# A change to a kernel

A Trainium2 kernel in raw Bass. Each change is traced through the code before it is run; then its result is given, and at the end why.

## The inputs

From the reference program:

~~~python
kernel_name = 'mk_decoder_postln_d2_seqx_r8_98fb0b'
~~~

The reference program's inputs, by name, type and shape:

~~~text
x: float32 [8, 128, 512]
ctx_4096: float32 [8, 128, 512]
mask_1x1xSxS2_ff0: float32 [1, 1, 128, 128]
L0_attn_w_down: float32 [128, 512]
L0_attn_b_down: float32 [128]
L0_attn_w_up: float32 [512, 128]
L0_attn_b_up: float32 [512]
L0_attn_gate1: float32 []
L0_attn_hy_in_w: float32 [552, 128]
L0_attn_hy_conv_w: float32 [288, 1, 7]
L0_attn_hy_conv_b: float32 [288]
L0_attn_hy_dt_bias: float32 [4]
L0_attn_hy_A_log: float32 [4]
L0_attn_hy_D: float32 [4]
L0_attn_hy_fcD_w: float32 [4, 256]
L0_attn_hy_norm_w: float32 [256]
L0_attn_hy_out_w: float32 [128, 256]
L0_xattn_Wq: float32 [1536, 512]
L0_xattn_Wk: float32 [384, 512]
L0_xattn_Wv: float32 [384, 512]
L0_xattn_Wo: float32 [512, 1536]
L0_ffn_gate_w: int32 [512, 1792]
L0_ffn_gate_z: int32 [4, 1792]
L0_ffn_gate_s: float32 [4, 1792]
L0_ffn_up_w: int32 [512, 1792]
L0_ffn_up_z: int32 [4, 1792]
L0_ffn_up_s: float32 [4, 1792]
L0_ffn_down_w: int32 [1792, 512]
L0_ffn_down_z: int32 [14, 512]
L0_ffn_down_s: float32 [14, 512]
L1_attn_w_qkv: float32 [1536, 512]
L1_attn_b_qkv: float32 [1536]
L1_attn_w_out: float32 [512, 512]
L1_attn_b_out: float32 [512]
L1_xattn_Wq: float32 [4096, 512]
L1_xattn_Wk: float32 [1024, 512]
L1_xattn_Wv: float32 [1024, 512]
L1_xattn_Wo: float32 [512, 4096]
L1_xattn_q_norm_w: float32 [128]
L1_xattn_k_norm_w: float32 [128]
L1_ffn_W: float32 [512, 512]
L1_ffn_b: float32 [512]
L1_ffn_A: float32 [8, 16, 512]
L1_ffn_B: float32 [8, 512, 16]
L1_ffn_router_W: float32 [8, 512]
L1_ffn_router_b: float32 [8]
~~~

## The kernel

This version passes the check below. Parts that the changes do not touch are left out, as marked.

~~~python
import math
from contextlib import ExitStack
import numpy as np
import concourse.bass as bass
from concourse import mybir
from concourse.alu_op_type import AluOpType as ALU
FP32 = mybir.dt.float32
F32R = mybir.dt.float32r
INT32 = mybir.dt.int32
ACT = mybir.ActivationFunctionType
AX = mybir.AxisListType.X
P = 128
B, S, D = 8, 128, 512
KC = D // P
TOK = B * S
HALF = 512
LN_EPS = 1e-5
def bc(ap, axis, shape):
    return ap.unsqueeze(axis).to_broadcast(shape)
# ... lines 20 to 23 left out
        self.xtok = sb("xtok", [P, B, D])
# ... lines 25 to 28 left out
        self.ident, self.ones = sb("ident", [P, P]), sb("ones", [P, P])
        self.minus_half = sb("minus_half", [P, 32])
# ... lines 31 to 33 left out
class Chain:
    def __init__(self, eng, sem, per=0, turn=0):
        self.eng, self.sem, self.base, self.n, self.per = eng, sem, turn * per, 0, per
    def step(self, ins):
        self.n += 1
        ins.then_inc(self.sem, 1)
        self.eng.wait_ge(self.sem, self.base + self.n)
    def end(self):
        assert self.n == self.per, (self.n, self.per)
# ... lines 43 to 67 left out
def norm_gpsimd(pool, m, s):
    pool.wait_ge(s["var"], 1)
    pool.tensor_tensor(m.rstd[:, :], m.var[:, :], m.minus_half[:, 0:B], ALU.pow).then_inc(s["rstd"], 1)
def norm_tensor(pe, m, s):
    for b in range(B):
        pe.wait_ge(s["x"], b + 1)
        if b >= 2:
            pe.wait_ge(s["lo"], b - 1)
        for c in range(KC):
            last = pe.transpose(m.norm_bank[b % 2][:, c * P:(c + 1) * P], m.xtok[:, b, c * P:(c + 1) * P], m.ident[:, :])
        last.then_inc(s["turned"], 1)
def norm_scalar(act, m, s):
    for b in range(B):
        act.wait_ge(s["turned"], b + 1)
        act.activation(m.xT_hi[:, :, b * P:(b + 1) * P], m.norm_bank[b % 2][:, :].rearrange("p (c n) -> p c n", c=KC),
                       ACT.Copy).then_inc(s["hi"], 1)
DM, DIN, DST, NH, HDIM, TAPS = 128, 256, 16, 4, 64, 7
CONV = DIN + 2 * DST
ZDT = DIN + 2 * NH
L = B
DIST = L - 1
LAYERS = 2
EXP_FLOOR = -200.0
A_LOG_CEIL = 84.0
def hydra_stage(nc, m, io, sem):
    with ExitStack() as ctx:
        def sb(name, shape, dt=FP32):
# ... lines 95 to 100 stand in the diff
        w_zdt = sb("w_zdt", [P, ZDT])
        w_xbc = sb("w_xbc", [P, CONV])
        taps = sb("taps", [P, TAPS, CONV])
        w_conv = sb("w_conv", [P, TAPS, CONV])
        conv_b = sb("conv_b", [P, CONV])
        dt_bias = sb("dt_bias", [P, NH])
        a_log = sb("a_log", [P, NH])
        d_skip = sb("d_skip", [P, NH])
        fcd = sb("fcd", [P, 2, NH])
        norm_w = sb("norm_w", [P, 2])
        w_out = sb("w_out", [P, 2, DM])
        w_up = sb("w_up", [P, D])
        b_up = sb("b_up", [P, D])
        gate = sb("gate", [P, 1])
# ... lines 115 to 120 stand in the diff
        dt_raw = sb("dt_raw", [P, L, 2, NH])
        dt = sb("dt", [P, 2, L, NH])
        sp = [sb(f"sp{i}", [P, L * 2 * NH]) for i in range(6)]
        neg_a = sb("neg_a", [P, NH])
        cb_prod = sb("cb_prod", [P, L, L, DST])
        cb = sb("cb", [P, L * L + L + 1])
# ... lines 127 to 155 stand in the diff
                sp_.dma_start(m.xtok[:, :, :], io["x"].rearrange("b s d -> s b d")).then_inc(ld["up"], 16)
                sp_.dma_start(w_up[:, :], io["w_upT"]).then_inc(ld["up"], 16)
                sp_.dma_start(b_up[:, :], io["b_up"].partition_broadcast(P)).then_inc(ld["up"], 16)
                sp_.wait_ge(s["mid"], 2)
                sp_.dma_start(xT0, io["ctxT"].rearrange("(c p) n -> p c n", p=P)).then_inc(ld["ctx"], 16)
                sp_.wait_ge(s["c_lo"], KC)
                for n, w in enumerate(("wk0", "wv0")):
                    width = KC * io[w].shape[1]
                    sp_.dma_start(m.pre[:, n * width:(n + 1) * width].rearrange("p (c n) -> p c n", c=KC),
                                  io[w].rearrange("(c p) n -> p c n", p=P)).then_inc(ld["kv"], 16)
# ... lines 166 to 171 stand in the diff
                pool.dma_start(a_log[:, :], io["a_log"].partition_broadcast(P)).then_inc(ld["small"], 16)
                pool.dma_start(d_skip[:, :], io["d_skip"].partition_broadcast(P)).then_inc(ld["small"], 16)
                pool.dma_start(gate[:, :], io["gate1"].partition_broadcast(P)).then_inc(ld["small"], 16)
                for c in range(2):
                    pool.dma_start(norm_w[:, c:c + 1], io["norm_w"][c * P:(c + 1) * P].rearrange("(p a) -> p a", a=1)).then_inc(ld["small"], 16)
                pool.dma_start(fcd[:, :, :], io["fcD_wT"].rearrange("(c p) n -> p c n", p=P)).then_inc(ld["small"], 16)
                pool.dma_start(w_out[:, :, :], io["out_wT"].rearrange("(c p) n -> p c n", p=P)).then_inc(ld["small"], 16)
                pool.memset(m.ident[:, :], 0.0).then_inc(s["ident"], 1)
                pool.wait_ge(s["ident"], 1)
                pool.affine_select(out=m.ident[:, :], in_=m.ident[:, :], compare_op=ALU.not_equal, fill=1.0, base=0,
                                   pattern=[[-1, P]], channel_multiplier=1).then_inc(s["ident"], 1)
                pool.memset(m.minus_half[:, :], -0.5).then_inc(s["consts"], 1)
                pool.memset(m.ones[:, :], 1.0).then_inc(s["consts"], 1)
                pool.wait_ge(ld["conv"], 16)
                pool.wait_ge(ld["in"], 48)
                pool.tensor_tensor(w_conv[:, :, :], taps[:, :, :], bc(w_xbc[:, :], 1, [P, TAPS, CONV]), ALU.mult).then_inc(s["wconv"], 1)
                pool.wait_ge(s["consts"], 2)
                pool.wait_ge(ld["ctx"], 16)
                for c in range(KC):
# ... lines 191 to 331 stand in the diff
                    ch.step(dve.tensor_tensor(z[:, :], z[:, :], e[:, :], ALU.mult))
                    ch.step(dve.tensor_tensor(z2[:, :], z[:, :], z[:, :], ALU.mult))
                    ch.step(dve.tensor_scalar(q[:, :], z2[:, :], 1.0 / 15, None, ALU.mult))
                    for n in (13, 11, 9, 7, 5, 3):
                        ch.step(dve.scalar_tensor_tensor(q[:, :], q[:, :], 1.0 / n, z2[:, :], ALU.add, ALU.mult))
                    ch.step(dve.scalar_tensor_tensor(q[:, :], q[:, :], 1.0, z[:, :], ALU.add, ALU.mult))
# ... lines 338 to 401 stand in the diff
    FEATS = G * HD
    KEYS = 2 * P
    UNITS = Q * B
    CTX_ITEMS = B + 2 * BLOCKS
    FILLS = UNITS
    PIECES_Q, PIECES_O = KC, BLOCKS
    STEPS = UNITS + 4
    with ExitStack() as ctx:
        def sb(name, shape, dt=FP32):
            return ctx.enter_context(nc.sbuf_tensor("xa0_" + name, shape, dt))
        def pb(name, n=HALF):
            return ctx.enter_context(nc.psum_tensor("xa0_" + name, [P, n], FP32))
        SLOT = KC * FEATS
        raw_k, raw_v = (m.pre[:, n * SLOT:(n + 1) * SLOT].rearrange("p (c n) -> p c n", c=KC) for n in range(2))
        raw_q = raw_k
        raw_o = m.pre[:, SLOT:2 * SLOT].rearrange("p (j n) -> p j n", j=BLOCKS)
        wide_hi, wide_lo = (sb(n, [P, 2, SLOT], F32R) for n in ("wide_hi", "wide_lo"))
        k_hi, k_lo, v_hi, v_lo = (w[:, n, :].rearrange("p (c n) -> p c n", c=KC) for n in range(2) for w in (wide_hi, wide_lo))
        q0_hi, q0_lo = (sb(n, [P, SLOT], F32R) for n in ("q_hi", "q_lo"))
        spare_hi, spare_lo = (x[:, 0:3, :].rearrange("p c n -> p (c n)") for x in (m.cT_hi, m.cT_lo))
        out_hi, out_lo = (x[:, 2 * TOK:2 * TOK + 2 * BLOCKS * P].rearrange("p (a n) -> p a n", a=2) for x in (spare_hi, spare_lo))
        kT = sb("kT", [P, BLOCKS, B, KEYS])
        v = sb("v", [P, B, 2, FEATS])
        qT = sb("qT", [P, 2, BLOCKS, 2 * P])
        prob = sb("prob", [P, 3, Q, KEYS])
        prT = sb("prT", [P, 2 * Q, P])
        peak, total, inv = (sb(n, [P, 3, Q]) for n in ("peak", "total", "inv"))
        score = pb("score", 4 * HALF)
# ... lines 430 to 443 left out
        def mixed(w, c):
# ... lines 445 to 451 left out
        with nc.Block() as block_:
            @block_.sync
            def _(sp):
                src = io["wq0"].rearrange("(c p) (g i n) -> p c g i n", p=P, g=G, i=Q)
# ... lines 456 to 521 left out
            def _(pe):
                def keys(out, x_hi, x_lo, j, h):
                    cols = slice(h * HALF, (h + 1) * HALF)
# ... lines 525 to 527 left out
                def values_of(out, x_hi, x_lo, b):
                    cols = slice(b * P, (b + 1) * P)
# ... lines 530 to 532 left out
                def queries(f, out):
                    p = f // 2
                    i, cols = p // 4, slice(p % 4 * 2 * P, (p % 4 + 1) * 2 * P)
# ... lines 536 to 607 left out
                def out_rows(u):
                    i = u // B
                    pe.wait_ge(s["out_lo"], u + 1)
                    pe.wait_ge(s["q"], min(u + 6, FILLS))
                    if u % B == 0:
                        pe.wait_ge(s["split_o"], PIECES_O * (i + 1))
                    if u:
                        pe.wait_ge(s["add"], u)
                    hi, lo = wo(i)
                    for j in range(BLOCKS):
                        cols = slice(j * P, (j + 1) * P)
                        last = three(pe, rows[:, :], out_hi[:, u % 2, cols], out_lo[:, u % 2, cols], hi[:, j, :], lo[:, j, :],
                                     j == 0, j == BLOCKS - 1)
                    last.then_inc(s["rows"], 1)
# ... lines 622 to 646 left out
            def _(act):
# ... lines 648 to 683 left out
                for t in range(STEPS):
# ... lines 685 to 693 left out
                    if t < UNITS:
# ... lines 695 to 697 left out
                        for r in range(G):
                            last = act.activation(prob[:, t % 3, r, :], score4[:, r, 0:KEYS], ACT.Exp, bias=peak[:, t % 3, r:r + 1],
                                                  accum_out=total[:, t % 3, r:r + 1])
# ... lines 701 to 735 left out
                        dve.tensor_tensor(m.xtok[:, b, :], m.xtok[:, b, :], rows[:, :], ALU.add).then_inc(s["add"], 1)
# ... lines 737 to 753 left out
def cross1_stage(nc, m, io, sem):
    G, HD, Q = 8, 128, 4
# ... lines 756 to 759 left out
    with ExitStack() as ctx:
        def sb(name, shape, dt=FP32):
            return ctx.enter_context(nc.sbuf_tensor("xa1_" + name, shape, dt))
        def pb(name):
            return ctx.enter_context(nc.psum_tensor("xa1_" + name, [P, HALF], FP32))
# ... lines 765 to 769 left out
        ssq, ms, rs = (sb(n, [P, Q + 1]) for n in ("ssq", "ms", "rs"))
# ... lines 771 to 777 left out
        qp, kvp, qt, kt, score, turn, mixed, rows = (pb(n) for n in ("qp", "kvp", "qt", "kt", "score", "turn", "mixed", "rows"))
# ... lines 779 to 783 left out
        with nc.Block() as block:
# ... lines 785 to 861 left out
            def _(pe):
                def project_kv(u):
                    g, b = u // B, u % B
                    cols = slice(b * P, (b + 1) * P)
# ... lines 866 to 876 left out
                def project_q(u):
                    g, b = u // B, u % B
                    cols = slice(b * P, (b + 1) * P)
# ... lines 880 to 921 left out
                def out_rows(u):
                    g = u // B
                    pe.wait_ge(s["out_lo"], u + 1)
                    if u % B == 0:
                        pe.wait_ge(s["split_o"], PIECES_O * (g + 1))
                    if u:
                        pe.wait_ge(s["add"], u)
                    for h in range(Q):
                        last = three(pe, rows[:, :], out_hi[:, u % 2, h, :], out_lo[:, u % 2, h, :],
                                     o_hi[:, g % 2, h, :], o_lo[:, g % 2, h, :], h == 0, h == Q - 1)
                    last.then_inc(s["rows"], 1)
# ... lines 933 to 968 left out
            def _(act):
# ... lines 970 to 975 left out
                for t in range(STEPS):
# ... lines 977 to 1013 left out
                    if 0 <= u < UNITS:
                        act.wait_ge(s["peak"], u + 1)
                        for h in range(Q):
                            last = act.activation(prob[:, u % 2, h, :], prob[:, u % 2, h, :], ACT.Exp, bias=peak[:, u % 2, h:h + 1],
                                                  accum_out=total[:, u % 2, h:h + 1])
# ... lines 1019 to 1044 left out
                        dve.tensor_tensor(m.xtok[:, b, :], m.xtok[:, b, :], rows[:, :], ALU.add).then_inc(s["add"], 1)
# ... lines 1046 to 1065 left out
                        dve.tensor_reduce(ssq[:, 0:Q], qn[:, :, :], AX, ALU.add).then_inc(s["ssq"], 1)
# ... lines 1067 to 1101 left out
MT = 2
TURNS = INNER // (MT * P)
WIDE = MT * P
TILES = INNER // P
def ffn_stage_inputs(sp, io, dest_q, dest_z, g, done):
    cols = slice(g * WIDE, (g + 1) * WIDE)
# ... lines 1108 to 1115 left out
def ffn0_stage(nc, m, io, sem):
    UNITS = 4 * TURNS
    RING = 6
    LAST = TURNS - 1
    with ExitStack() as ctx:
        def sb(name, shape, dt=FP32):
            return ctx.enter_context(nc.sbuf_tensor("ff_" + name, shape, dt))
        def pb(name):
            return ctx.enter_context(nc.psum_tensor("ff_" + name, [P, HALF], FP32))
# ... lines 1125 to 1139 left out
        mid, end, drain = {}, {}, []
# ... lines 1141 to 1214 left out
                def out_rows(g, b):
                    r = B * g + b
                    half = b // 4
                    pe.wait_ge(s["dn_lo"], MT * (g + 1))
                    pe.wait_ge(s["h_lo"], 4 * g + 2 * (half + 1))
                    if r >= 2:
                        pe.wait_ge(s["add"], r - 1)
                    for k in range(MT):
                        last = three(pe, rows[r % 2][:, :], h_hi[:, g % 2, k, b * P:(b + 1) * P], h_lo[:, g % 2, k, b * P:(b + 1) * P],
                                     dn_hi[:, g % 2, k, :], dn_lo[:, g % 2, k, :], k == 0, k == MT - 1)
                    last.then_inc(s["rows"], 1)
# ... lines 1226 to 1307 left out
                    dve.tensor_tensor(m.xtok[:, b, :], m.xtok[:, b, :], rows[r % 2][:, :], ALU.add).then_inc(s["add"], 1)
# ... lines 1309 to 1351 left out
AC = AH // HC
# ... lines 1353 to 1368 left out
        last = pe.transpose(bank[:, c * P:(c + 1) * P], m.xtok[:, b, c * P:(c + 1) * P], m.ident[:, :])
# ... lines 1370 to 1377 left out
def self_stage(nc, m, io, sem):
    UNITS = B * AC
    PAIR = 2 * P
    ROW = 32
    PADDED = AH * ROW
    STEPS = 4 * (B - 1) + 12
    SMALL = 3 * AC + 2
    with ExitStack() as ctx:
        def sb(name, shape, dt=FP32):
            return ctx.enter_context(nc.sbuf_tensor("sa_" + name, shape, dt))
        def pb(name, n=HALF):
            return ctx.enter_context(nc.psum_tensor("sa_" + name, [P, n], FP32))
# ... lines 1390 to 1395 left out
        KEYS = AC * 2 * PAIR
        kv = sb("kv", [P, 2, KEYS + 2 * PADDED])
# ... lines 1398 to 1405 left out
        bias = sb("bias", [P, 3, AC])
# ... lines 1407 to 1480 left out
                        pool.tensor_tensor(m.cT_lo[:, k, :], raw_c[:, k, :], raw(m.cT_hi[:, k, :]), ALU.subtract).then_inc(s["c_lo"], 1)
# ... lines 1482 to 1517 left out
                def out_rows(b):
                    pe.wait_ge(s["oT_lo"], AC * (b + 1))
                    pe.wait_ge(s["o_lo"], 1)
                    for c in range(AC):
                        last = three(pe, proj[:, :], oT_hi[:, b % 2, c, :], oT_lo[:, b % 2, c, :], wo_hi[:, c, :], wo_lo[:, c, :],
                                     c == 0, c == AC - 1)
                    last.then_inc(s["rows"], 1)
# ... lines 1525 to 1658 left out
                        dve.tensor_tensor(m.xtok[:, b, :], m.xtok[:, b, :], proj[:, :], ALU.add).then_inc(s["add"], 1)
# ... lines 1660 to 1687 left out
                        dve.tensor_copy(m.cT_hi[:, k, :], raw_c[:, k, :]).then_inc(s["c_hi"], 1)
# ... lines 1689 to 1692 left out
def lora_stage(nc, m, io, sem):
    with ExitStack() as ctx:
        def sb(name, shape, dt=FP32):
            return ctx.enter_context(nc.sbuf_tensor("lo_" + name, shape, dt))
        def pb(name):
            return ctx.enter_context(nc.psum_tensor("lo_" + name, [P, HALF], FP32))
# ... lines 1699 to 1701 left out
        bias = sb("bias", [P, D])
# ... lines 1703 to 1712 left out
        small = pb("small")
# ... lines 1714 to 1797 left out
                    dve.tensor_tensor(m.xtok[:, b, :], m.xtok[:, b, :], rows[b % 2][:, :], ALU.add).then_inc(s["add"], 1)
# ... lines 1799 to 1802 left out
def program(nc, io):
    with ExitStack() as ctx:
        def sb(name, shape, dt=FP32):
            return ctx.enter_context(nc.sbuf_tensor(name, shape, dt))
        m = Memory(sb)
        early = ctx.enter_context(ExitStack())
        m.pre = early.enter_context(nc.sbuf_tensor("pre", [P, KC * TOK], FP32))
# ... lines 1810 to 1814 left out
            def sem(name):
                used.append(nc.alloc_semaphore(name))
                return used[-1]
# ... lines 1818 to 1825 left out
    bias = slopes[:, None] * np.arange(1 - S, 1, dtype=np.float32)[None, :]
# ... lines 1827 to 1852 left out
    arrays, io = {}, {}
# ... lines 1854 to 1856 left out
        io[name] = tensor
# ... lines 1858 to 1861 left out
~~~

## The check

Each version is built for the chip and then run in the instruction-level simulator with its race detector on. The run must end, and the outputs must be finite and agree with the reference within bounds. A version can fail by a data race, a semaphore race, a deadlock, NaN or inf, wrong values, a read of memory that it has not written, or a refusal by the build. The simulator fills memory that was never written with NaN and refuses most reads of bytes that still belong to an earlier tile.

## Change 1, to the kernel above

~~~diff
--- before.py
+++ after.py
@@ -95,6 +95,7 @@
             return ctx.enter_context(nc.sbuf_tensor("hy_" + name, shape, dt))
         def pb(name, n=HALF):
             return ctx.enter_context(nc.psum_tensor("hy_" + name, [P, n], FP32))
+        PRODS, GATED = 3, 4
         xT0 = m.pre[:, :].rearrange("p (c n) -> p c n", c=KC)
         w_down = sb("w_down", [P, KC, DM])
         b_down = sb("b_down", [P, 1])
@@ -115,6 +116,7 @@
         mix = sb("mix", [P, 2])
         x_mid = sb("x_mid", [P, TOK])
         uT = sb("uT", [P, TOK])
+        u_tok = sb("u_tok", [P, 2, DM])
         z_act = sb("z_act", [P, L, DIN])
         xbc = sb("xbc", [P, L, CONV])
         xsT = sb("xsT", [P, 2, TOK])
@@ -127,29 +129,32 @@
         seg = sb("seg", [P, 2, DIST, L, NH])
         dec = sb("dec", [P, 2, DIST, L, NH])
         mixw = sb("mixw", [P, (L * L + L + 1) * NH])
-        prod = [sb(f"prod{i}", [P, L, DIN]) for i in range(2)]
-        yz = sb("yz", [P, L, DIN])
+        prod = [sb(f"prod{i}", [P, L, DIN]) for i in range(PRODS)]
+        yz = sb("yz", [P, GATED, DIN])
         junk = sb("junk", [P, DIN])
         ssq = sb("ssq", [P, L])
         msq = sb("msq", [P, L])
         rms = sb("rms", [P, L])
-        yT = sb("yT", [P, 2, TOK])
+        yT = sb("yT", [P, 2, 2, P])
         hm = sb("hm", [P, TOK])
         bank = [pb(f"bank{i}") for i in range(6)]
         skip_bank = pb("skip_bank", L * NH)
-        ld = {n: sem("hy_ld_" + n) for n in ("x", "gelu", "in", "conv", "small", "up", "ctx", "kv")}
+        ld = {n: sem("hy_ld_" + n) for n in ("x0", "x1", "gelu", "in", "conv", "small", "up", "ctx", "kv")}
         s = {n: sem("hy_" + n) for n in (
-            "ident", "consts", "mid", "mid_act", "u", "wconv", "alpha", "alpha_exp", "a_exp", "na", "z_mm",
+            "ident", "consts", "mid", "mid_act", "wconv", "w_out", "alpha", "alpha_exp", "a_exp", "na", "z_mm",
             "z_out", "c_mm", "c_out", "xbc", "xs_tr", "xs_T", "skip", "chain", "pool", "sp_in", "sp_exp",
-            "seg", "dec", "w_ok", "prod", "y_mm", "yz", "ssq", "msq", "rms", "yn", "y_tr", "y_T", "o_mm",
-            "mixed", "up_mm", "xres", "resid", "c_hi", "c_lo")}
+            "seg", "dec", "prod", "half", "y_mm", "yz", "ssq", "msq", "rms", "y_tr", "y_T", "o_mm", "o_out",
+            "u_tr", "u", "mixed", "up_mm", "xres", "resid", "c_hi", "c_lo")}
+        def token(t):
+            return slice(t * P, (t + 1) * P)
         with nc.Block() as block:
             @block.sync
             def _(sp_):
-                for c in range(KC):
-                    sp_.dma_start(xT0[:, c, :], io["xT"].rearrange("(c p) n -> p c n", p=P)[:, c, :]).then_inc(ld["x"], 16)
                 sp_.dma_start(w_down[:, :, :], io["w_downT"].rearrange("(c p) n -> p c n", p=P)).then_inc(ld["gelu"], 16)
                 sp_.dma_start(b_down[:, :], io["b_down"].rearrange("(p a) -> p a", a=1)).then_inc(ld["gelu"], 16)
+                for h in range(2):
+                    cols = slice(h * HALF, (h + 1) * HALF)
+                    sp_.dma_start(xT0[:, :, cols], io["xT"].rearrange("(c p) n -> p c n", p=P)[:, :, cols]).then_inc(ld[f"x{h}"], 16)
                 sp_.dma_start(w_zdt[:, 0:DIN], io["in_wT"][:, 0:DIN]).then_inc(ld["in"], 16)
                 sp_.dma_start(w_zdt[:, DIN:ZDT], io["in_wT"][:, DIN + CONV:DIN + CONV + 2 * NH]).then_inc(ld["in"], 16)
                 sp_.dma_start(w_xbc[:, :], io["in_wT"][:, DIN:DIN + CONV]).then_inc(ld["in"], 16)
@@ -166,6 +171,13 @@
                 sp_.wait_ge(ld["kv"], 32)
             @block.gpsimd
             def _(pool):
+                def halves(n, t):
+                    pool.wait_ge(s["prod"], n + 1)
+                    x = prod[n % PRODS]
+                    pool.tensor_tensor(x[:, 0:L // 2, :], x[:, 0:L // 2, :], x[:, L // 2:L, :], ALU.add).then_inc(s["half"], 1)
+                def root(n, t):
+                    pool.wait_ge(s["msq"], n + 1)
+                    pool.tensor_tensor(rms[:, t:t + 1], msq[:, t:t + 1], m.minus_half[:, 0:1], ALU.pow).then_inc(s["rms"], 1)
                 pool.dma_start(taps[:, :, :], io["conv_w"].partition_broadcast(P)).then_inc(ld["conv"], 16)
                 pool.dma_start(conv_b[:, :], io["conv_b"].partition_broadcast(P)).then_inc(ld["small"], 16)
                 pool.dma_start(dt_bias[:, :], io["dt_bias"].partition_broadcast(P)).then_inc(ld["small"], 16)
@@ -191,141 +203,188 @@
                     pool.tensor_tensor(m.cT_hi[:, c:c + 1, :], xT0[:, c:c + 1, :], bc(m.ones[:, 0:1], 2, [P, 1, TOK]), ALU.mult).then_inc(s["c_hi"], 1)
                     pool.wait_ge(s["c_hi"], c + 1)
                     pool.tensor_tensor(m.cT_lo[:, c, :], xT0[:, c, :], raw(m.cT_hi[:, c, :]), ALU.subtract).then_inc(s["c_lo"], 1)
-                with pool.Fori(0, LAYERS) as i:
-                    pool.wait_ge(s["msq"], i + 1)
-                    pool.tensor_tensor(rms[:, :], msq[:, :], m.minus_half[:, 0:L], ALU.pow).then_inc(s["rms"], 1)
+                for i in range(LAYERS):
+                    for t in range(L + 3):
+                        if t < L:
+                            halves(L * i + t, t)
+                        if t >= 3:
+                            root(L * i + t - 3, t - 3)
             @block.tensor
             def _(pe):
-                pe.wait_ge(ld["x"], 16 * KC)
+                def z_and_dt(i, t):
+                    u = uT if i else x_mid
+                    if i:
+                        pe.wait_ge(s["u"], L * i - 1 if t == 0 else L * i)
+                    else:
+                        pe.wait_ge(s["mid_act"], t // 4 + 1)
+                    if t >= 2:
+                        pe.wait_ge(s["z_out"], L * i + t - 1)
+                    pe.matmul(bank[t % 2][:, 0:ZDT], u[:, token(t)], w_zdt[:, :], start=True, stop=True).then_inc(s["z_mm"], 1)
+                def conv(i, t):
+                    u = uT if i else x_mid
+                    if t >= 4:
+                        pe.wait_ge(s["c_out"], L * i + t - 3)
+                    first = max(0, TAPS - 1 - t)
+                    for k in range(first, TAPS):
+                        last = pe.matmul(bank[2 + t % 4][:, 0:CONV], u[:, token(t - (TAPS - 1) + k)], w_conv[:, k, :],
+                                         start=k == first, stop=k == TAPS - 1)
+                    last.then_inc(s["c_mm"], 1)
+                def turn_xs(i, t):
+                    n = L * i + t
+                    pe.wait_ge(s["xbc"], n + 1)
+                    pe.wait_ge(s["z_out"], L * i + L)
+                    if t >= 2:
+                        pe.wait_ge(s["xs_T"], n - 1)
+                    for c in range(2):
+                        last = pe.transpose(bank[t % 2][:, c * P:(c + 1) * P], xbc[:, t, c * P:(c + 1) * P], m.ident[:, :])
+                    last.then_inc(s["xs_tr"], 1)
+                def skip(i, t):
+                    pe.wait_ge(s["xs_T"], L * i + t + 1)
+                    for c in range(2):
+                        last = pe.matmul(skip_bank[:, t * NH:(t + 1) * NH], xsT[:, c, token(t)], fcd[:, c, :], start=c == 0, stop=c == 1)
+                    last.then_inc(s["skip"], 1)
+                def mixed_sum(i, t):
+                    n = L * i + t
+                    pe.wait_ge(s["half"], n + 1)
+                    if t >= 2:
+                        pe.wait_ge(s["yz"], n - 1)
+                    for src in range(L // 2):
+                        last = pe.matmul(bank[2 + t % 2][:, 0:DIN], m.ident[:, :], prod[n % PRODS][:, src, :], start=src == 0, stop=src == L // 2 - 1)
+                    last.then_inc(s["y_mm"], 1)
+                def turn_y(i, t):
+                    n = L * i + t
+                    pe.wait_ge(s["yz"], n + 1)
+                    if t >= 2:
+                        pe.wait_ge(s["y_T"], n - 1)
+                    for c in range(2):
+                        last = pe.transpose(bank[4 + t % 2][:, c * P:(c + 1) * P], yz[:, t % GATED, c * P:(c + 1) * P], m.ident[:, :])
+                    last.then_inc(s["y_tr"], 1)
+                def project_out(i, t):
+                    n = L * i + t
+                    pe.wait_ge(s["y_T"], n + 1)
+                    if t >= 2:
+                        pe.wait_ge(s["u"], n - 1)
+                    for c in range(2):
+                        last = pe.matmul(bank[t % 2][:, 0:DM], yT[:, t % 2, c, :], w_out[:, c, :], start=c == 0, stop=c == 1)
+                    last.then_inc(s["o_mm"], 1)
+                def turn_u(i, t):
+                    n = L * i + t
+                    pe.wait_ge(s["o_out"], n + 1)
+                    pe.transpose(bank[t % 2][:, DM:2 * DM], u_tok[:, t % 2, :], m.ident[:, :]).then_inc(s["u_tr"], 1)
                 pe.wait_ge(ld["gelu"], 32)
                 for h in range(2):
+                    pe.wait_ge(ld[f"x{h}"], 16)
                     for c in range(KC):
-                        last = pe.matmul(bank[h][:, :], w_down[:, c, :], xT0[:, c, h * HALF:(h + 1) * HALF],
+                        last = pe.matmul(bank[2 + h][:, :], w_down[:, c, :], xT0[:, c, h * HALF:(h + 1) * HALF],
                                          start=c == 0, stop=c == KC - 1)
                     last.then_inc(s["mid"], 1)
-                pe.wait_ge(s["wconv"], 1)
+                pe.wait_ge(ld["in"], 48)
                 pe.wait_ge(s["ident"], 2)
-                pe.wait_ge(ld["small"], 16 * 9)
-                with pe.Fori(0, LAYERS) as i:
-                    pe.wait_ge(s["u"], 2 * i + 2)
+                for i in range(LAYERS):
                     for t in range(L):
+                        z_and_dt(i, t)
+                    if i == 0:
+                        pe.wait_ge(s["wconv"], 1)
+                        pe.wait_ge(s["w_out"], 2)
+                    for t in range(L):
+                        conv(i, t)
                         if t >= 2:
-                            pe.wait_ge(s["z_out"], L * i + t - 1)
-                        pe.matmul(bank[t % 2][:, 0:ZDT], uT[:, t * P:(t + 1) * P], w_zdt[:, :],
-                                  start=True, stop=True).then_inc(s["z_mm"], 1)
-                        if t >= 2:
-                            pe.wait_ge(s["c_out"], L * i + t - 1)
-                        first = max(0, TAPS - 1 - t)
-                        for k in range(first, TAPS):
-                            src = t - (TAPS - 1) + k
-                            last = pe.matmul(bank[2 + t % 2][:, 0:CONV], uT[:, src * P:(src + 1) * P], w_conv[:, k, :],
-                                             start=k == first, stop=k == TAPS - 1)
-                        last.then_inc(s["c_mm"], 1)
-                    for t in range(L):
-                        pe.wait_ge(s["xbc"], L * i + t + 1)
-                        if t >= 2:
-                            pe.wait_ge(s["xs_T"], L * i + t - 1)
-                        for c in range(2):
-                            last = pe.transpose(bank[4 + t % 2][:, c * P:(c + 1) * P], xbc[:, t, c * P:(c + 1) * P], m.ident[:, :])
-                        last.then_inc(s["xs_tr"], 1)
-                    for t in range(L):
-                        pe.wait_ge(s["xs_T"], L * i + t + 1)
-                        for c in range(2):
-                            last = pe.matmul(skip_bank[:, t * NH:(t + 1) * NH], xsT[:, c, t * P:(t + 1) * P], fcd[:, c, :],
-                                             start=c == 0, stop=c == 1)
-                    last.then_inc(s["skip"], 1)
-                    for t in range(L):
-                        pe.wait_ge(s["prod"], L * i + t + 1)
-                        if t >= 2:
-                            pe.wait_ge(s["yz"], L * i + t - 1)
-                        for src in range(L):
-                            last = pe.matmul(bank[t % 2][:, 0:DIN], m.ident[:, :], prod[t % 2][:, src, :],
-                                             start=src == 0, stop=src == L - 1)
-                        last.then_inc(s["y_mm"], 1)
-                    for t in range(L):
-                        pe.wait_ge(s["yn"], L * i + t + 1)
-                        if t >= 2:
-                            pe.wait_ge(s["y_T"], 2 * (L * i + t - 1))
-                        for c in range(2):
-                            last = pe.transpose(bank[2 + t % 2][:, c * P:(c + 1) * P], yz[:, t, c * P:(c + 1) * P], m.ident[:, :])
-                        last.then_inc(s["y_tr"], 1)
-                    for h in range(2):
-                        pe.wait_ge(s["y_T"], 2 * (L * i + L))
-                        for c in range(2):
-                            last = pe.matmul(bank[4 + h][:, :], w_out[:, c, :], yT[:, c, h * HALF:(h + 1) * HALF],
-                                             start=c == 0, stop=c == 1)
-                        last.then_inc(s["o_mm"], 1)
+                            turn_xs(i, t - 2)
+                        if t >= 4:
+                            skip(i, t - 4)
+                    for t in range(L - 2, L):
+                        turn_xs(i, t)
+                    for t in range(L - 4, L):
+                        skip(i, t)
+                    for t in range(L + 4):
+                        if t < L:
+                            mixed_sum(i, t)
+                        if 2 <= t < L + 2:
+                            turn_y(i, t - 2)
+                        if 3 <= t < L + 3:
+                            project_out(i, t - 3)
+                        if t >= 4:
+                            turn_u(i, t - 4)
                 pe.wait_ge(ld["up"], 48)
                 for b in range(B):
                     pe.wait_ge(s["mixed"], b // 4 + 1)
                     if b >= 2:
                         pe.wait_ge(s["resid"], b - 1)
-                    pe.matmul(bank[b % 2][:, :], hm[:, b * P:(b + 1) * P], w_up[:, :], start=True, stop=True).then_inc(s["up_mm"], 1)
+                    pe.matmul(bank[2 + b % 2][:, :], hm[:, token(b)], w_up[:, :], start=True, stop=True).then_inc(s["up_mm"], 1)
             @block.scalar
             def _(act):
+                def silu_xbc(i, t):
+                    act.wait_ge(s["c_out"], L * i + t + 1)
+                    act.activation(xbc[:, t, :], xbc[:, t, :], ACT.Silu).then_inc(s["xbc"], 1)
+                def out_xsT(i, t):
+                    act.wait_ge(s["xs_tr"], L * i + t + 1)
+                    act.activation(xsT[:, :, token(t)], bank[t % 2][:, 0:DIN].rearrange("p (c n) -> p c n", c=2), ACT.Copy).then_inc(s["xs_T"], 1)
+                def square(i, t):
+                    n = L * i + t
+                    act.wait_ge(s["yz"], n + 1)
+                    if n:
+                        act.wait_ge(s["ssq"], n)
+                    act.activation(junk[:, :], yz[:, t % GATED, :], ACT.Square, accum_out=ssq[:, t:t + 1]).then_inc(s["ssq"], 1)
+                def out_yT(i, t):
+                    act.wait_ge(s["y_tr"], L * i + t + 1)
+                    if L * i + t >= 2:
+                        act.wait_ge(s["o_mm"], L * i + t - 1)
+                    act.activation(yT[:, t % 2, :, :], bank[4 + t % 2][:, 0:DIN].rearrange("p (c n) -> p c n", c=2), ACT.Copy).then_inc(s["y_T"], 1)
+                def out_rows(i, t):
+                    n = L * i + t
+                    act.wait_ge(s["o_mm"], n + 1)
+                    act.wait_ge(s["rms"], n + 1)
+                    if n >= 2:
+                        act.wait_ge(s["u_tr"], n - 1)
+                    act.activation(u_tok[:, t % 2, :], bank[t % 2][:, 0:DM], ACT.Copy, scale=rms[:, t:t + 1]).then_inc(s["o_out"], 1)
+                def out_uT(i, t):
+                    act.wait_ge(s["u_tr"], L * i + t + 1)
+                    act.activation(uT[:, token(t)], bank[t % 2][:, DM:2 * DM], ACT.Copy).then_inc(s["u"], 1)
                 for h in range(2):
                     act.wait_ge(s["mid"], h + 1)
-                    act.activation(x_mid[:, h * HALF:(h + 1) * HALF], bank[h][:, :], ACT.Gelu, bias=b_down[:, :]).then_inc(s["mid_act"], 1)
-                for h in range(2):
-                    act.wait_ge(s["mid_act"], h + 1)
-                    act.activation(uT[:, h * HALF:(h + 1) * HALF], x_mid[:, h * HALF:(h + 1) * HALF], ACT.Copy).then_inc(s["u"], 1)
+                    act.activation(x_mid[:, h * HALF:(h + 1) * HALF], bank[2 + h][:, :], ACT.Gelu, bias=b_down[:, :]).then_inc(s["mid_act"], 1)
                 act.wait_ge(ld["small"], 16 * 9)
                 act.activation(sp[0][:, 0:1], gate[:, :], ACT.Exp, scale=-1.0).then_inc(s["alpha_exp"], 1)
                 act.wait_ge(s["na"], 1)
                 act.activation(neg_a[:, :], a_log[:, :], ACT.Exp).then_inc(s["a_exp"], 1)
-                with act.Fori(0, LAYERS) as i:
+                for i in range(LAYERS):
                     for t in range(L):
                         act.wait_ge(s["z_mm"], L * i + t + 1)
                         act.activation(z_act[:, t, :], bank[t % 2][:, 0:DIN], ACT.Silu)
                         act.activation(dt_raw[:, t, :, :].rearrange("p a h -> p (a h)"), bank[t % 2][:, DIN:ZDT], ACT.Copy).then_inc(s["z_out"], 1)
-                        act.wait_ge(s["c_out"], L * i + t + 1)
-                        act.activation(xbc[:, t, :], xbc[:, t, :], ACT.Silu).then_inc(s["xbc"], 1)
                     act.wait_ge(s["sp_in"], i + 1)
                     act.activation(sp[1][:, :], sp[0][:, :], ACT.Exp).then_inc(s["sp_exp"], 1)
                     for t in range(L):
-                        act.wait_ge(s["xs_tr"], L * i + t + 1)
-                        act.activation(xsT[:, :, t * P:(t + 1) * P], bank[4 + t % 2][:, 0:DIN].rearrange("p (c n) -> p c n", c=2),
-                                       ACT.Copy).then_inc(s["xs_T"], 1)
-                    act.wait_ge(s["seg"], i + 1)
-                    act.activation(dec[:, :, :, :, :], dec[:, :, :, :, :], ACT.Exp).then_inc(s["dec"], 1)
-                    for t in range(L):
-                        act.wait_ge(s["yz"], L * i + t + 1)
-                        if t:
-                            act.wait_ge(s["ssq"], L * i + t)
-                        act.activation(junk[:, :], yz[:, t, :], ACT.Square, accum_out=ssq[:, t:t + 1]).then_inc(s["ssq"], 1)
-                    for t in range(L):
-                        act.wait_ge(s["y_tr"], L * i + t + 1)
-                        for c in range(2):
-                            act.activation(yT[:, c, t * P:(t + 1) * P], bank[2 + t % 2][:, c * P:(c + 1) * P], ACT.Copy,
-                                           scale=norm_w[:, c:c + 1]).then_inc(s["y_T"], 1)
-                    for h in range(2):
-                        act.wait_ge(s["o_mm"], 2 * i + h + 1)
-                        act.activation(uT[:, h * HALF:(h + 1) * HALF], bank[4 + h][:, :], ACT.Copy).then_inc(s["u"], 1)
+                        silu_xbc(i, t)
+                        if t == 5:
+                            act.wait_ge(s["seg"], i + 1)
+                            act.activation(dec[:, :, :, :, :], dec[:, :, :, :, :], ACT.Exp).then_inc(s["dec"], 1)
+                        if t >= 2:
+                            out_xsT(i, t - 2)
+                    for t in range(L - 2, L):
+                        out_xsT(i, t)
+                    for t in range(2, L + 4):
+                        if t < L + 2:
+                            square(i, t - 2)
+                            out_yT(i, t - 2)
+                        if 3 <= t < L + 3:
+                            out_rows(i, t - 3)
+                        if t >= 4:
+                            out_uT(i, t - 4)
             @block.vector
             def _(dve):
-                dve.memset(seg[:, :, :, :, :], 0.0).then_inc(s["pool"], 1)
-                dve.wait_ge(ld["small"], 16 * 9)
-                dve.tensor_scalar(a_log[:, :], a_log[:, :], A_LOG_CEIL, None, ALU.min).then_inc(s["na"], 1)
-                dve.wait_ge(s["alpha_exp"], 1)
-                pre = Chain(dve, s["alpha"])
-                pre.step(dve.tensor_scalar(sp[2][:, 0:1], sp[0][:, 0:1], 1.0, None, ALU.add))
-                pre.step(dve.reciprocal(sp[3][:, 0:1], sp[2][:, 0:1]))
-                pre.step(dve.tensor_scalar(mix[:, 0:1], sp[3][:, 0:1], 1.0, None, ALU.add))
-                pre.step(dve.tensor_scalar(mix[:, 1:2], sp[3][:, 0:1], -1.0, 1.0, ALU.mult, ALU.add))
-                dve.wait_ge(s["a_exp"], 1)
-                pre.step(dve.tensor_scalar(neg_a[:, :], neg_a[:, :], -1.0, None, ALU.mult))
-                dve.wait_ge(s["pool"], 1)
-                with dve.Fori(0, LAYERS) as i:
-                    ch = Chain(dve, s["chain"], 47, i)
-                    for t in range(L):
-                        dve.wait_ge(s["c_mm"], L * i + t + 1)
-                        dve.tensor_tensor(xbc[:, t, :], bank[2 + t % 2][:, 0:CONV], conv_b[:, :], ALU.add).then_inc(s["c_out"], 1)
+                ch = Chain(dve, s["chain"])
+                v, e, z, z2, q = sp[2], sp[1], sp[3], sp[4], sp[5]
+                def conv_bias(i, t):
+                    dve.wait_ge(s["c_mm"], L * i + t + 1)
+                    dve.tensor_tensor(xbc[:, t, :], bank[2 + t % 4][:, 0:CONV], conv_b[:, :], ALU.add).then_inc(s["c_out"], 1)
+                def softplus_in(i):
                     dve.wait_ge(s["z_out"], L * i + L)
-                    v, e, z, z2, q = sp[2], sp[1], sp[3], sp[4], sp[5]
                     ch.step(dve.tensor_tensor(v[:, :].rearrange("p (a t h) -> p a t h", a=2, h=NH),
                                               dt_raw[:, :, :, :].rearrange("p t a h -> p a t h"),
                                               dt_bias[:, :].unsqueeze(1).unsqueeze(1).to_broadcast([P, 2, L, NH]), ALU.add))
                     dve.scalar_tensor_tensor(sp[0][:, :], v[:, :], -1.0, v[:, :], ALU.mult, ALU.min).then_inc(s["sp_in"], 1)
+                def softplus_out(i):
                     dve.wait_ge(s["sp_exp"], i + 1)
                     ch.step(dve.tensor_scalar(q[:, :], e[:, :], 2.0, None, ALU.add))
                     ch.step(dve.reciprocal(z[:, :], q[:, :]))
@@ -338,64 +397,110 @@
                     ch.step(dve.tensor_scalar(v[:, :], v[:, :], 0.0, None, ALU.max))
                     ch.step(dve.scalar_tensor_tensor(dt[:, :, :, :].rearrange("p a t h -> p (a t h)"), q[:, :], 2.0, v[:, :],
                                                      ALU.mult, ALU.add))
+                def distances():
                     for d in range(1, DIST):
                         n = DIST - d
                         dve.tensor_tensor(seg[:, 0, d, 0:n, :], seg[:, 0, d - 1, 0:n, :], dt[:, 0, d:d + n, :], ALU.add).then_inc(s["chain"], 1)
                         ch.n += 1
                         ch.step(dve.tensor_tensor(seg[:, 1, d, d + 1:L, :], seg[:, 1, d - 1, d + 1:L, :], dt[:, 1, 1:1 + n, :], ALU.add))
+                def exponents():
                     ch.step(dve.tensor_tensor(dec[:, :, :, :, :].rearrange("p a d s h -> p (a d s) h"),
                                               seg[:, :, :, :, :].rearrange("p a d s h -> p (a d s) h"),
                                               bc(neg_a[:, :], 1, [P, 2 * DIST * L, NH]), ALU.mult))
                     dve.tensor_scalar(dec[:, :, :, :, :], dec[:, :, :, :, :], EXP_FLOOR, None, ALU.max).then_inc(s["seg"], 1)
+                def decays(i):
+                    dve.wait_ge(s["dec"], i + 1)
+                    for a in range(2):
+                        ch.step(dve.tensor_tensor(dec[:, a, :, :, :], dec[:, a, :, :, :], bc(dt[:, a, :, :], 1, [P, DIST, L, NH]), ALU.mult))
+                def diag(t0, s0, n):
+                    o = (L * t0 + s0) * NH
+                    return mixw[:, o:o + n * (L + 1) * NH].rearrange("p (n k) -> p n k", k=(L + 1) * NH)[:, :, 0:NH]
+                def cdiag(t0, s0, n):
+                    o = L * t0 + s0
+                    return cb[:, o:o + n * (L + 1)].rearrange("p (n k) -> p n k", k=L + 1)[:, :, 0:1].to_broadcast([P, n, NH])
+                def mixing_weights(i):
                     dve.wait_ge(s["xbc"], L * i + L)
                     ch.step(dve.tensor_tensor(cb_prod[:, :, :, :], bc(xbc[:, :, DIN + DST:CONV], 2, [P, L, L, DST]),
                                               bc(xbc[:, :, DIN:DIN + DST], 1, [P, L, L, DST]), ALU.mult))
                     ch.step(dve.tensor_reduce(cb[:, 0:L * L], cb_prod[:, :, :, :].rearrange("p t s n -> p (t s) n"), AX, ALU.add))
-                    dve.wait_ge(s["dec"], i + 1)
-                    for a in range(2):
-                        ch.step(dve.tensor_tensor(dec[:, a, :, :, :], dec[:, a, :, :, :], bc(dt[:, a, :, :], 1, [P, DIST, L, NH]), ALU.mult))
-                    def diag(t0, s0, n):
-                        o = (L * t0 + s0) * NH
-                        return mixw[:, o:o + n * (L + 1) * NH].rearrange("p (n k) -> p n k", k=(L + 1) * NH)[:, :, 0:NH]
-                    def cdiag(t0, s0, n):
-                        o = L * t0 + s0
-                        return cb[:, o:o + n * (L + 1)].rearrange("p (n k) -> p n k", k=L + 1)[:, :, 0:1].to_broadcast([P, n, NH])
                     for d in range(DIST):
                         n = DIST - d
                         dve.tensor_tensor(diag(d + 1, 0, n), cdiag(d, 0, n), dec[:, 0, d, 0:n, :], ALU.mult).then_inc(s["chain"], 1)
                         dve.tensor_tensor(diag(0, d + 1, n), cdiag(1, d + 1, n), dec[:, 1, d, d + 1:L, :], ALU.mult).then_inc(s["chain"], 1)
                         ch.n += 2
-                    dve.wait_ge(s["skip"], i + 1)
+                    dve.wait_ge(s["skip"], L * i + L)
                     ch.step(dve.tensor_tensor(diag(0, 0, L), skip_bank[:, :].rearrange("p (t h) -> p t h", h=NH),
                                               bc(d_skip[:, :], 1, [P, L, NH]), ALU.add))
-                    ch.end()
-                    for t in range(L + 1):
+                def products(i, t):
+                    n = L * i + t
+                    if n >= PRODS:
+                        dve.wait_ge(s["y_mm"], n - PRODS + 1)
+                    dve.tensor_tensor(prod[n % PRODS][:, :, :].rearrange("p s (h n) -> p s h n", h=NH),
+                                      xbc[:, :, 0:DIN].rearrange("p s (h n) -> p s h n", h=NH),
+                                      bc(mixw[:, t * L * NH:(t + 1) * L * NH].rearrange("p (s h) -> p s h", h=NH), 3,
+                                         [P, L, NH, HDIM]), ALU.mult).then_inc(s["prod"], 1)
+                def gated(i, t):
+                    n = L * i + t
+                    dve.wait_ge(s["y_mm"], n + 1)
+                    if n >= GATED:
+                        dve.wait_ge(s["y_tr"], n - GATED + 1)
+                        dve.wait_ge(s["ssq"], n - GATED + 1)
+                    dve.tensor_tensor(yz[:, t % GATED, :], bank[2 + t % 2][:, 0:DIN], z_act[:, t, :], ALU.mult).then_inc(s["yz"], 1)
+                def mean_square(i, t):
+                    dve.wait_ge(s["ssq"], L * i + t + 1)
+                    dve.tensor_scalar(msq[:, t:t + 1], ssq[:, t:t + 1], 1.0 / DIN, 1e-5, ALU.mult, ALU.add).then_inc(s["msq"], 1)
+                dve.memset(seg[:, :, :, :, :], 0.0).then_inc(s["pool"], 1)
+                dve.wait_ge(ld["small"], 16 * 9)
+                dve.tensor_scalar(a_log[:, :], a_log[:, :], A_LOG_CEIL, None, ALU.min).then_inc(s["na"], 1)
+                for c in range(2):
+                    dve.tensor_scalar(w_out[:, c, :], w_out[:, c, :], norm_w[:, c:c + 1], None, ALU.mult).then_inc(s["w_out"], 1)
+                dve.wait_ge(s["alpha_exp"], 1)
+                pre = Chain(dve, s["alpha"])
+                pre.step(dve.tensor_scalar(sp[2][:, 0:1], sp[0][:, 0:1], 1.0, None, ALU.add))
+                pre.step(dve.reciprocal(sp[3][:, 0:1], sp[2][:, 0:1]))
+                pre.step(dve.tensor_scalar(mix[:, 0:1], sp[3][:, 0:1], 1.0, None, ALU.add))
+                pre.step(dve.tensor_scalar(mix[:, 1:2], sp[3][:, 0:1], -1.0, 1.0, ALU.mult, ALU.add))
+                dve.wait_ge(s["a_exp"], 1)
+                pre.step(dve.tensor_scalar(neg_a[:, :], neg_a[:, :], -1.0, None, ALU.mult))
+                dve.wait_ge(s["pool"], 1)
+                for i in range(LAYERS):
+                    if i == LAYERS - 1:
+                        for h in range(2):
+                            cols = slice(h * HALF, (h + 1) * HALF)
+                            pre.step(dve.tensor_scalar(x_mid[:, cols], x_mid[:, cols], mix[:, 0:1], None, ALU.mult))
+                    softplus_in(i)
+                    conv_bias(i, 0)
+                    conv_bias(i, 1)
+                    softplus_out(i)
+                    conv_bias(i, 2)
+                    conv_bias(i, 3)
+                    conv_bias(i, 4)
+                    distances()
+                    conv_bias(i, 5)
+                    exponents()
+                    if i == 0:
+                        dve.wait_ge(ld["up"], 48)
+                        dve.scalar_tensor_tensor(m.xtok[:, :, :], m.xtok[:, :, :], 2.0, bc(b_up[:, :], 1, [P, B, D]),
+                                                 ALU.mult, ALU.add).then_inc(s["xres"], 1)
+                    conv_bias(i, 6)
+                    decays(i)
+                    conv_bias(i, 7)
+                    mixing_weights(i)
+                    for t in range(L + 3):
                         if t < L:
-                            if t >= 2:
-                                dve.wait_ge(s["y_mm"], L * i + t - 1)
-                            dve.tensor_tensor(prod[t % 2][:, :, :].rearrange("p s (h n) -> p s h n", h=NH),
-                                              xbc[:, :, 0:DIN].rearrange("p s (h n) -> p s h n", h=NH),
-                                              bc(mixw[:, t * L * NH:(t + 1) * L * NH].rearrange("p (s h) -> p s h", h=NH), 3,
-                                                 [P, L, NH, HDIM]), ALU.mult).then_inc(s["prod"], 1)
-                        if t:
-                            dve.wait_ge(s["y_mm"], L * i + t)
-                            dve.tensor_tensor(yz[:, t - 1, :], bank[(t - 1) % 2][:, 0:DIN], z_act[:, t - 1, :], ALU.mult).then_inc(s["yz"], 1)
-                    dve.wait_ge(s["ssq"], L * i + L)
-                    dve.tensor_scalar(msq[:, :], ssq[:, :], 1.0 / DIN, 1e-5, ALU.mult, ALU.add).then_inc(s["msq"], 1)
-                    dve.wait_ge(s["rms"], i + 1)
-                    for t in range(L):
-                        dve.tensor_scalar(yz[:, t, :], yz[:, t, :], rms[:, t:t + 1], None, ALU.mult).then_inc(s["yn"], 1)
-                dve.wait_ge(ld["up"], 48)
-                dve.scalar_tensor_tensor(m.xtok[:, :, :], m.xtok[:, :, :], 2.0, bc(b_up[:, :], 1, [P, B, D]), ALU.mult, ALU.add).then_inc(s["xres"], 1)
+                            products(i, t)
+                        if 2 <= t < L + 2:
+                            gated(i, t - 2)
+                        if t >= 3:
+                            mean_square(i, t - 3)
+                dve.wait_ge(s["xres"], 1)
                 for h in range(2):
                     cols = slice(h * HALF, (h + 1) * HALF)
-                    dve.wait_ge(s["u"], 2 * LAYERS + h + 1)
-                    pre.step(dve.tensor_scalar(x_mid[:, cols], x_mid[:, cols], mix[:, 0:1], None, ALU.mult))
+                    dve.wait_ge(s["u"], L * (LAYERS - 1) + 4 * (h + 1))
                     dve.scalar_tensor_tensor(hm[:, cols], uT[:, cols], mix[:, 1:2], x_mid[:, cols], ALU.mult, ALU.add).then_inc(s["mixed"], 1)
-                dve.wait_ge(s["xres"], 1)
                 for b in range(B):
                     dve.wait_ge(s["up_mm"], b + 1)
-                    dve.tensor_tensor(m.xtok[:, b, :], m.xtok[:, b, :], bank[b % 2][:, :], ALU.add).then_inc(s["resid"], 1)
+                    dve.tensor_tensor(m.xtok[:, b, :], m.xtok[:, b, :], bank[2 + b % 2][:, :], ALU.add).then_inc(s["resid"], 1)
 def cross0_stage(nc, m, io, sem):
     G, HD, Q = 4, 96, 4
     ROW, BLOCKS = 32, 3
~~~

### Trace

1. Hunks in order.
- Constants `PRODS, GATED = 3, 4`. New `u_tok`; `prod` has three slots; `yz` has four token slots; `yT` has two.
- Semaphores: `ld["x"]` becomes `x0`, `x1`; `w_out`, `half`, `o_out`, `u_tr` are added; `w_ok`, `yn` go.
- Sync: x loads by column halves, after the `gelu` loads.
- Pool: `halves` folds eight sources into four; `root` is per token.
- PE: python loops; z on banks 0-1, conv on 2-5, xs transposes on 0-1, sums on 2-3, y transposes on 4-5, projection and u transpose on 0-1.
- Act: Silu, dec Exp and evacuations are interleaved; the rms scale moves to `out_rows`.
- DVE: `norm_w` folds into `w_out`; `x_mid` scaling and `xres` move earlier; the layer is pipelined.

2. Space and semaphores. `prod` grows 8 KiB, `yz` shrinks 4 KiB, `yT` shrinks 6 KiB, `u_tok` adds 1 KiB: net minus 1 KiB per partition. Names go from 41+8 to 44+9. PSUM is unchanged: six banks plus `skip_bank`.

3. Loads. Does each half reach PE intact? Each of `x0`, `x1` has one DMA of 16, and PE waits 16 before half h. `gelu` has two DMAs, waited at 32. `xT0` is overwritten by ctx only after `mid` >= 2, whose increments ride on the last matmul of each half. PE lost its `small` wait; `fcd` and `w_out` are instead covered by `pe.wait_ge(s["w_out"], 2)`, which DVE raises after `ld["small"]` >= 144. The small DMAs are conv_b, dt_bias, a_log, d_skip, gate, two norm_w, fcd, w_out: nine. `w_zdt` is covered by `in` >= 48.

4. Mathematics of the fold. `yT[:, t%2, c, :]` is [din, tokens], `w_out[:, c, :]` is [din, DM]; the product is [tokens, DM], where rms is one value per partition. `norm_w[:, c:c+1]` scales din rows, which are the partitions of `w_out`. `turn_u` returns [DM, tokens] into `uT`. Scale after a linear map is the same result. `ACT.Copy` with a [P,1] scale was already used for `norm_w`.

5. Banks 0 and 1. z(0): t=0, 1 are fresh; t=2 waits `z_out` >= 1. `turn_xs` waits `z_out` >= 8, and t=2 waits `xs_T` >= 1. `project_out(0)` follows all `skip` calls, which waited `xs_T` >= 8, so both banks are drained. `project_out(2)` waits `u` >= 1, the `out_uT(0)` read of the same bank. `turn_u(t)` writes columns 128-255 of the bank that `out_rows(t)` reads, after `o_out` >= n+1. Layer 1, t=0 waits `u` >= 7: is seven enough for bank 0 and all its readers? `out_uT(0,6)` raises `u` to seven and is the last reader of bank 0; token 7 uses bank 1, and z at t=1 waits 8. It reads token 0 of `uT`, which is complete.

6. Banks 2 to 5. Gelu reads banks 2 and 3; z at t=4 waits `mid_act` >= 2, before conv. conv(4) waits `c_out` >= 1, freeing bank 2; conv(7) waits 4. `mixed_sum(0)` waits `half`, which follows `prod`, which follows DVE's `xbc` >= 8 wait, so every `c_out` has fired. `mixed_sum(2)` waits `yz` >= 1. `turn_y(2)` waits `y_T` >= 1. Layer 1 conv starts on 2-5: PE has waited `yz` 8 and `y_T` 8. Up matmuls reuse 2-3 after `yz` 16 and wait `resid`.

7. Could a start flag damage an open group? `project_out` with start clears bank bits, but the neighbouring transpose does not accumulate; the Trainium skill's PSUM page says clearing touches bits, not data. `skip` runs its eight four-column groups one after another, and DVE reads only at `skip` >= L*i+8.

8. Rings. `products` n=3 waits `y_mm` >= 1, so PE finished slot 0, and PE had waited `half`. n=8 uses slot 2 and waits 6, sum 5, also slot 2. All three users index `n % PRODS`. `gated` n=4 waits `y_tr` >= 1 and `ssq` >= 1; n=8 waits 5; eight is a multiple of four, so `t % GATED` continues. `yT` n=2 waits `o_mm` >= 1. `u_tok` n=2 waits `u_tr` >= 1. The in-place Pool add uses the same address for output and first input, in SBUF, and each lane stays on its partition.

9. Deadlock in the conv phase. Act must pass z, then Exp at `sp_in`; DVE raises that before any conv_bias. Act t=5 waits `c_out` 6, then `seg`; DVE issues conv_bias(5), then `exponents`. conv(5) on PE needs iteration 4: `turn_xs(2)` with `xbc` 3 and `xs_T` 1, `skip(0)`; Act iteration 2 supplies `xs_T` 1. conv(7) follows iteration 6: `turn_xs(4)` needs `xs_T` 3 from Act iteration 4. `decays` needs Act's Exp at iteration 5, already possible. No cycle.

10. Deadlock in the y phase, middle trip t=6. DVE: products(6) waits sum 3; gated(4) waits sum 4, `y_tr` 1; mean_square(3) waits `ssq` 4. PE iteration 4 does sum 4 after iteration 3's `turn_y(1)`, `project_out(0)`. Act t=5 does square(3), after t=4's `out_rows(1)`, which needs rms 2, so mean_square(1) of DVE iteration 4. All point backwards. Last trips: DVE and Pool end at t=10 with token 7; PE and Act end at t=11 with `turn_u(7)`, `out_uT(7)`. Pool's root(3) waits `msq` 4 behind halves(6), which waits for products(6), and DVE issues that before mean_square(3).

11. Chain without turns. `ch` has base 0 and `n` runs over both layers; `distances` adds one plus a step, `mixing_weights` adds two per trip, matching the increments. A step waits for all of them on one in-order engine. Same-engine reads of fresh data (q, dt, seg, dec, cb, mixw) each follow a `step` wait; the skill's Vector page demands such a wait. `sp[0]` has a cross-engine wait.

12. Moved `x_mid` scaling. Does PE still read unscaled `x_mid`? Layer 0 z and conv are its readers; DVE has by then waited `c_mm` 8 and later `y_mm` 8. Layer 1 uses `uT`. `hm` halves wait `u` >= 12 and 16. `xtok` is loaded by Sync before its `mid` wait, so `ld["up"]` 48 blocks nothing, and `resid` waits `xres`.

13. Cross-layer reuse. `z_act` layer 1 follows `z_mm`, after PE saw every `yz`. `ssq` columns: Act waited `rms` 8, hence DVE's reads, before layer 1. `junk` waits `ssq` n. `uT` token writes in layer 1 follow all conv reads, as `u_tr` comes later on PE.

14. Weighing. No unordered pair, cycle or wrong count was found. The riskiest new access is layer 1's z into bank 0 with `u` at seven; `pe.wait_ge(s["u"], L * i - 1 if t == 0 else L * i)` closes it, since token 6 is the last reader of that bank. How semaphores are recycled between stages stands in unseen lines. The forecast is a pass.

Verdict before the run: it passes the check (chance of passing: 87 in 100).

### Result

The version passed the check. It also gave the right result on a Trainium2 chip.

## Why change 1 passed

A near version failed with a data race:

~~~text
PsumBankConflict: PSUM bank conflict (core 0): Activation READ(hy_bank1) and the earlier PE WRITE(hy_bank1) both use PSUM bank 1, partitions 0-31, and nothing orders them: the earlier instruction is PE instruction #10 and engine Activation is only synchronized with PE instructions through #8.
Prior Instruction I-186 :  PE Matmult wait:S[hy_mid_act]>=1 out=[dt.float32@hy_bank1_set:[[512, 128], [1, 264]]] in=[dt.float32@hy_w_zdt_set:[[264, 128], [1, 264]], dt.float32@hy_x_mid_set+128:[[1024, 128], [1, 128]]] start_tensor_calc=True stop_tensor_calc=True tile_size=(128, 128) tile_position=(0, 0)  update:S[hy_z_mm]++1
[cut]
~~~

From that version to this one:

~~~diff
--- before.py
+++ after.py
@@ -276,5 +276,5 @@
                     pe.wait_ge(ld[f"x{h}"], 16)
                     for c in range(KC):
-                        last = pe.matmul(bank[h][:, :], w_down[:, c, :], xT0[:, c, h * HALF:(h + 1) * HALF],
+                        last = pe.matmul(bank[2 + h][:, :], w_down[:, c, :], xT0[:, c, h * HALF:(h + 1) * HALF],
                                          start=c == 0, stop=c == KC - 1)
                     last.then_inc(s["mid"], 1)
@@ -343,5 +343,5 @@
                 for h in range(2):
                     act.wait_ge(s["mid"], h + 1)
-                    act.activation(x_mid[:, h * HALF:(h + 1) * HALF], bank[h][:, :], ACT.Gelu, bias=b_down[:, :]).then_inc(s["mid_act"], 1)
+                    act.activation(x_mid[:, h * HALF:(h + 1) * HALF], bank[2 + h][:, :], ACT.Gelu, bias=b_down[:, :]).then_inc(s["mid_act"], 1)
                 act.wait_ge(ld["small"], 16 * 9)
                 act.activation(sp[0][:, 0:1], gate[:, :], ACT.Exp, scale=-1.0).then_inc(s["alpha_exp"], 1)
~~~

The near version breaks at the start of layer 0. The old kernel also ran the down projection in `bank[h]`, but PE then waited `pe.wait_ge(s["u"], 2 * i + 2)`, and both `u` increments came after both Gelu reads.

The change drops that wait. For t=0 and t=1, `z_and_dt(0, t)` waits only `pe.wait_ge(s["mid_act"], t // 4 + 1)`, so t=1 can start after one Gelu. That is enough for its data, because token 1 lies in the first half of `x_mid`, but it writes `bank[1]`.

In the near version Gelu h=1 still reads `bank[h]`, which is bank 1. The message names exactly this: PE #10, waiting `S[hy_mid_act]>=1`, writes 264 columns of `hy_bank1`, while Activation is synchronized with PE only through #8. Eight down matmuls come first, then z(0) as #9 and z(1) as #10.

Here both the matmul and the Gelu use `bank[2 + h][:, :]`. Banks 0 and 1 are therefore fresh for z. Bank 2 is next written by `conv(0, 0)`, after z at t=4 has waited `mid_act` >= 2.

The deciding rule is in the Trainium skill's PSUM page and in the message: two engines must not use one bank and quadrant at once without an order.

The trace in hindsight. Step 6 decided it: "Gelu reads banks 2 and 3; z at t=4 waits `mid_act` >= 2, before conv". Step 5 adds that z at t=0 and t=1 finds banks 0 and 1 fresh. Together these close the risk that the near version's run exposes, although step 14 ranks layer 1's first z as riskiest.

Step 2 is false in "from 41+8 to 44+9". Four names are added and two removed, so the new count is 43+9.

Step 14 left semaphore recycling between stages to lines not printed. The pass shows that no fault the check detects arose there.

To carry over. When a wait for a whole phase is split into per-half waits, check each write's PSUM bank as well as its input data: a count that covers the operand may leave another engine still reading that bank.
